# Macaron block: quantised feed-forward, Mamba selective scan, quantised feed-forward

A Trainium2 kernel in Tile, and a series of changes to it. Each change is traced through the code, then its result is given.

The kernel cuts each sequence into chunks of 512 tokens and runs five stages per chunk as Python generators: stage_f1 (first feed-forward), stage_m1 (convolution and projections), stage_z (gate), scan (sixteen states) and stage_out (output projection and second feed-forward). The list `work` interleaves the generators by sorted times, which fixes the order in which the code writes instructions. TensorE does matmuls and transposes into PSUM, ScalarE evaluates activations and evacuates PSUM, and VectorE and GpSimd do the elementwise work, with the recurrence on VectorE as `tensor_tensor_scan`. Scan states are accumulated into the DRAM tile `accd[s]` by DMAs with `accum_op=ALU.add` and read back by `load_y`. Semaphores come from the recorded accesses to each tile, the tiles of each SBUF tag in BUFS share a fixed number of slots, and `set_order` pins each engine's issue order from a cost model whose edges include the slot reuse.

## The inputs

The reference program's inputs, by name, type and shape:

~~~text
L0_attn_hidden_states: float32 [8, 1024, 256]
L0_attn_norm_w: float32 [256]
L0_attn_norm_b: float32 [256]
L0_attn_in_proj_w: float32 [256, 1024]
L0_attn_conv_w: float32 [512, 4]
L0_attn_conv_b: float32 [512]
L0_attn_x_proj_w: float32 [512, 96]
L0_attn_dt_proj_w: float32 [64, 512]
L0_attn_dt_proj_b: float32 [512]
L0_attn_A_log: float32 [512, 16]
L0_attn_D_param: float32 [512]
L0_attn_out_proj_w: float32 [512, 256]
L0_ffn_w_gate: float32 [704, 256]
L0_ffn_w_up: float32 [704, 256]
L0_ffn_w_down: float32 [256, 704]
~~~

## The kernel

This version passes the check below.

~~~python
import heapq
from collections import defaultdict
from contextlib import ExitStack
import concourse.bass as bass
import concourse.tile as tile
from concourse import mybir
from concourse._compat import with_exitstack
from concourse.masks import make_identity
F32 = mybir.dt.float32
BF16 = mybir.dt.bfloat16
I32 = mybir.dt.int32
AF = mybir.ActivationFunctionType
ALU = mybir.AluOpType
AX = mybir.AxisListType
ET = mybir.EngineType
PSUM = bass.MemoryType.PSUM
DRAM = bass.MemoryType.DRAM
P = 128
T = 512
T_F = -2.5
SPLIT = ((512, 512), (512, 512), (512, 512))
FIRST = ((-2.5, -1.2), (-1.3, 0.25))
ENDV = 0
T_M = -1.1
E_M = 0.2
T_Z = 0.5
PSP = (3, 2, 1)
PSM = ((0,), (1,), (2,), (2,), (0, 1), (1, 0, 1, 0, 2), (2, 1))
K_F = 4
K_M = 2
K_O = 5
HS = 2
HE = 2
KS = 1
KE = 1
W_T = ((0.01, 0.08, 0.085), (0.02, 0.09, 0.095), (0.15, 0.25, 0.3), 0.2)
BE = (0,)
CE = (1,)
BUFS = {
    'accd': 4, 'bcol': 2, 'big': 2, 'bu': 6, 'carry': 2, 'cbc': 2, 'cd': 4, 'da': 3, 'delta': 2,
    'duT': 4, 'h': 4, 'h2': 2, 'hnT': 2, 'ht': 1, 'mv': 4, 'ncar': 2, 'qm': 2, 'qr': 4, 'qs': 4,
    'rstd': 4, 'st': 4, 'sz': 1, 'szd': 4, 't2k': 3, 've': 2, 'x1d': 5, 'x4': 3,
    'xn': 2, 'xpad': 2, 'xpr': 1, 'xt': 2,
}
T_O = 0.1
XN = 2
HN = 2
DG = 2
YG = 2
CM = 1
ENG = {
    'hx': 'vector', 'hq': 'gpsimd', 'y': 'gpsimd', 'ud': 'gpsimd', 'du': 'gpsimd', 'xx':
    'gpsimd', 'xq': 'gpsimd', 'wx': 'gpsimd', 'wq': 'gpsimd',
}
NT = T // P
DM = 256
DI = 512
ND = DI // P
NS = 16
KC = 4
RK = 64
FF = 704
FH = FF // 2
NF = 6
BLK = 16
EPS = 1e-5
LO = [min(k * P, FF - P) for k in range(NF)]
QA = 1.296875 * 2**22
QC = (0.163 * 2**22) ** 0.5
WEIGHT = 0.04
LOOK = 60
PASSES = 7
TICK = 10240 / 3
PORT = 200
SLACK = 20000
WARM = 3060
BANK = 1 << 30
LAG = {
    (ET.DVE, ET.DVE): 127, (ET.DVE, ET.PE): 130, (ET.DVE, ET.Activation): 120, (ET.DVE, ET.Pool): 150,
    (ET.DVE, ET.SP): 150, (ET.Activation, ET.Activation): 140, (ET.Activation, ET.PE): 170,
    (ET.Activation, ET.DVE): 155, (ET.Activation, ET.Pool): 180, (ET.Activation, ET.SP): 180,
    (ET.Pool, ET.Pool): 105, (ET.Pool, ET.PE): 160, (ET.Pool, ET.Activation): 110,
    (ET.Pool, ET.DVE): 160, (ET.Pool, ET.SP): 160, (ET.PE, ET.PE): 0, (ET.PE, ET.DVE): 240,
    (ET.PE, ET.Activation): 220, (ET.PE, ET.Pool): 220, (ET.PE, ET.SP): 220,
}
def on_chip(a):
    return bass.MemoryType.DRAM not in str(getattr(a.bass_ap.tensor, "space", bass.MemoryType.DRAM))
def in_psum(a):
    return bass.MemoryType.PSUM in str(getattr(a.bass_ap.tensor, "space", ""))
def dims(a):
    return [tuple(d) for d in a.bass_ap.ap]
def size(a):
    n = 1
    for _, k in dims(a)[1:]:
        n *= k
    return n
def extent(a):
    t, d, off = a.bass_ap.tensor, dims(a), a.bass_ap.offset
    if in_psum(a):
        return t.name, 0, BANK
    if on_chip(a):
        row = 1
        for k in list(t.shape)[1:]:
            row *= k
        d, off = d[1:], off % row
    return t.name, off, off + sum(s * (k - 1) for s, k in d)
def price(i, outs, ins):
    kind, eng = type(i).__name__, i.engine
    n = max([size(a) for a in outs + ins] + [1])
    psum = bool(ins) and in_psum(ins[0])
    if kind == "InstDMACopy":
        nbytes = 4
        for _, k in dims(outs[0]):
            nbytes *= k
        return (920, nbytes / 185, 0, False) if eng == ET.Pool else (475, nbytes / 360, 0, False)
    if eng == ET.PE:
        cols = size(outs[0]) * (2 if i.is_transpose else 4)
        return cols / 2.4 + 6, 0, cols * dims(ins[0])[0][1] / P, False
    if eng == ET.Activation:
        hold = n / 1.2 + (51 if psum else 93) + 93 * sum(size(a) == 1 for a in ins[1:])
        return (hold + 2566, -1283, 0, False) if "Softplus" in str(i.func) else (hold, 0, 0, False)
    from_sbuf = sum(size(a) > 1 and on_chip(a) and not in_psum(a) for a in ins)
    if eng == ET.DVE:
        one = kind in ("InstTensorScalarPtr", "InstTensorCopy") and sum(size(a) > 1 for a in ins) == 1
        fast = one and from_sbuf == 1 and not in_psum(outs[0])
        scan = getattr(i, "is_tensor_tensor_scan", False)
        f = 6 if kind == "InstReciprocal" else 2 if scan else 0.5 if fast else 1
        return n * f / 0.96 + 69 + 61 * sum(size(a) == 1 for a in ins), 0, 0, fast or from_sbuf > 1
    port = from_sbuf > 0
    if kind == "InstTensorTensor" and "pow" in str(i.op):
        return 1045, 0, 0, port
    if kind == "InstTensorTensor":
        return n * (1.667 if dims(ins[1])[-1][0] == 0 else 2.106) + (148 if n > 16 else 100), 0, 0, port
    if kind == "InstTensorScalarPtr":
        slow = sum(size(a) == 1 for a in ins) > 1
        return (n * 4 + 190 if slow else n + 170), 0, 0, port
    return n + (38 if kind == "InstMemset" else 176), 0, 0, port
class Graph:
    def __init__(self, insts, tags, nbuf):
        self.insts = insts
        self.n = len(insts)
        self.eng = [i.engine for i in insts]
        self.engines = sorted(set(self.eng), key=str)
        self.dma = [type(i).__name__ == "InstDMACopy" for i in insts]
        self.cost = []
        pred = [{} for _ in insts]
        users, seen = defaultdict(list), defaultdict(list)
        def dep(x, y, full):
            if x != y:
                pred[x][y] = pred[x].get(y, False) or full
        for x, i in enumerate(insts):
            outs = [a for a in i.outs if hasattr(a, "bass_ap")]
            ins = [a for a in i.ins if hasattr(a, "bass_ap")]
            self.cost.append(price(i, outs, ins))
            writes = [extent(a) for a in outs]
            reads = [extent(a) for a in ins] + (writes if self.dma[x] else [])
            both = [(a, False) for a in reads] + [(a, True) for a in writes]
            for (name, lo, hi), w in both:
                for y, l, h, yw in seen[name]:
                    if (w or yw) and l <= hi and lo <= h:
                        dep(x, y, True)
                    elif hi == BANK and self.eng[x] == self.eng[y]:
                        dep(x, y, False)
            for name, lo, hi in writes:
                seen[name] = [q for q in seen[name] if not (lo <= q[1] and q[2] <= hi)]
            for (name, lo, hi), w in both:
                seen[name].append((x, lo, hi, w))
                users[name].append(x)
        for x in range(1, 12):
            for y in range(x):
                if self.eng[x] == self.eng[y]:
                    dep(x, y, False)
        tiles = defaultdict(list)
        for name, tag in tags:
            if users[name]:
                tiles[tag].append(users[name])
        for tag, uses in tiles.items():
            slots = []
            for k, u in enumerate(uses):
                for x in u[1:]:
                    dep(x, u[0], False)
                if k:
                    dep(u[0], uses[k - 1][0], False)
                if k < nbuf[tag]:
                    slots.append(u)
                else:
                    j = min(range(len(slots)), key=lambda j: max(slots[j]))
                    for y in slots[j]:
                        dep(u[0], y, True)
                    slots[j] = u
        self.succ = [[] for _ in insts]
        self.before = [[] for _ in insts]
        for x, p in enumerate(pred):
            for y, full in p.items():
                hold, late = self.cost[y][:2]
                d = 0 if not full else hold + late + (1560 if self.dma[y] else LAG[self.eng[y], self.eng[x]])
                self.succ[y].append((x, full, d))
                self.before[x].append((y, full, d))
    def paths(self):
        left = [len(p) for p in self.before]
        stack = [x for x in range(self.n) if not left[x]]
        order = []
        while stack:
            x = stack.pop()
            order.append(x)
            for y, _, _ in self.succ[x]:
                left[y] -= 1
                if not left[y]:
                    stack.append(y)
        path = [0.0] * self.n
        for x in reversed(order):
            path[x] = max([self.cost[x][0]] + [d + path[y] for y, _, d in self.succ[x]])
        return path
    def plan(self, prio, back=False):
        cost, eng = self.cost, self.eng
        look = 0 if back else LOOK
        free = dict.fromkeys(self.engines, 0.0)
        wait = {e: [] for e in self.engines}
        ready = {e: [] for e in self.engines}
        left = [len(p) for p in (self.succ if back else self.before)]
        at = [0.0] * self.n
        start = [0.0] * self.n
        order = []
        dma_free = 0.0
        held, holder = 0.0, None
        passed = defaultdict(float)
        for x in range(self.n):
            if not left[x]:
                heapq.heappush(wait[eng[x]], (0.0, x))
        for _ in range(self.n):
            t, k = min((free[e] if ready[e] else max(free[e], wait[e][0][0]), k)
                       for k, e in enumerate(self.engines) if ready[e] or wait[e])
            e = self.engines[k]
            while wait[e] and wait[e][0][0] <= t + look:
                x = heapq.heappop(wait[e])[1]
                heapq.heappush(ready[e], (prio[x], x))
            q = heapq.heappop(ready[e])
            x = q[1]
            if e == ET.DVE and cost[x][3] and holder != e and held > max(t, at[x]) + PORT:
                other = [r for r in ready[e] if not cost[r[1]][3] and r[0] < q[0] + SLACK]
                if other:
                    r = min(other)
                    ready[e].remove(r)
                    ready[e].append(q)
                    heapq.heapify(ready[e])
                    x = r[1]
            t = max(t, at[x])
            hold, late, cols, port = cost[x]
            if port:
                if holder != e:
                    t = max(t, held)
                held, holder = t + hold, e
            start[x] = t
            order.append(x)
            free[e] = t + hold
            more = 0.0
            if not back and e == ET.PE:
                if passed[t // TICK - 1] < WARM:
                    more = hold
                passed[(t + hold + more) // TICK] += cols
                free[e] += more
            elif not back and self.dma[x]:
                dma_free = max(t + hold + 650, dma_free) + late
                more = dma_free + 907 - (t + hold + 1560 + late)
            for y, full, d in (self.before if back else self.succ)[x]:
                if back:
                    v = t + max(0.0, d + hold - cost[y][0])
                else:
                    v = t + d + (more if full else 0.0)
                at[y] = max(at[y], v)
                left[y] -= 1
                if not left[y]:
                    heapq.heappush(wait[eng[y]], (at[y], y))
        return max(t + c[0] for t, c in zip(start, cost)), order, start
def set_order(tc, tags, nbuf):
    insts = [i for i in tc.nc.cur_bb.bb.instructions if type(i).__name__ != "BassTilePoolBoundary"]
    g = Graph(insts, tags, nbuf)
    path = g.paths()
    found = [g.plan([x - WEIGHT * path[x] for x in range(g.n)])]
    for _ in range(PASSES):
        total, _, start = g.plan([-s - c[0] for s, c in zip(found[-1][2], g.cost)], back=True)
        found.append(g.plan([total - s - c[0] for s, c in zip(start, g.cost)]))
    prev = {}
    for x in min(found, key=lambda f: f[0])[1]:
        e = g.eng[x]
        if e in prev:
            tc.add_manual_dep(insts[x], insts[prev[e]].name, mybir.DependencyInfo(
                mybir.DependencyClass.NoSync, mybir.DependencyReason.DATA), reason="issue order")
        prev[e] = x
@with_exitstack
def macaron(ctx: ExitStack, tc: tile.TileContext, x_in, norm_w, norm_b, in_w, conv_w,
            conv_b, xp_w, dt_w, dt_b, a_log, d_par, out_w, w_gate, w_up, w_down, out):
    nc = tc.nc
    NB, L, _ = x_in.shape
    chunks = []
    for b in range(NB):
        t = 0
        for n in SPLIT[0] if b == 0 else SPLIT[2] if b == NB - 1 else SPLIT[1]:
            chunks.append((b, t, n))
            t += n
    S = len(chunks)
    const = ctx.enter_context(tc.tile_pool(name="const", bufs=1))
    sb = ctx.enter_context(tc.tile_pool(name="sb", bufs=2))
    pools = [ctx.enter_context(tc.tile_pool(name=f"ps{i}", bufs=b, space=PSUM)) for i, b in enumerate(PSP)]
    psb = ctx.enter_context(tc.tile_pool(name="psb", bufs=8 - sum(PSP), space=PSUM))
    kind, turn = [0], [-1] * len(PSM)
    tags = []
    nbuf = {**BUFS, "nm": BUFS["rstd"], "nmean": BUFS["ve"], "psb": 8 - sum(PSP), **{f"ps{i}": b for i, b in enumerate(PSP)}}
    class Pool:
        def __init__(self, pool):
            self.p = pool
        def tile(self, *a, **k):
            t = self.p.tile(*a, **k)
            tags.append((t.name, k["tag"]))
            return t
    dr = ctx.enter_context(tc.tile_pool(name="dr", bufs=3, space=DRAM))
    sb, psb, dr = Pool(sb), Pool(psb), Pool(dr)
    pools = [Pool(q) for q in pools]
    def pst(shape, name):
        turn[kind[0]] += 1
        i = PSM[kind[0]][turn[kind[0]] % len(PSM[kind[0]])]
        t = pools[i].tile([P, 512], F32, tag=f"ps{i}", name=name)
        n = 1
        for k in shape[1:]:
            n *= k
        v = t[: shape[0], :n]
        if len(shape) == 3:
            v = v.rearrange("p (a b) -> p a b", a=shape[1])
        return v
    ident = const.tile([P, P], F32, name="ident")
    make_identity(nc, ident)
    mhalf = const.tile([P, NT], F32, name="mhalf")
    nc.gpsimd.memset(mhalf, -0.5)
    def cload(shape, src, name):
        t = const.tile(shape, F32, name=name)
        loads.append((t, src))
        return t
    loads = []
    def eng(what):
        return getattr(nc, ENG[what])
    inw = cload([P, 2, 2 * DI], in_w.rearrange("(c p) n -> p c n", p=P), "inw")
    xpw = cload([P, ND, RK + 2 * NS], xp_w.rearrange("(c p) n -> p c n", p=P), "xpw")
    dtw = cload([RK, DI], dt_w, "dtw")
    outw = cload([P, ND, DM], out_w.rearrange("(c p) n -> p c n", p=P), "outw")
    nw = cload([P, 2], norm_w.rearrange("(c p) -> p c", p=P), "nw")
    nb = cload([P, 2], norm_b.rearrange("(c p) -> p c", p=P), "nb")
    cw = cload([P, ND, KC], conv_w.rearrange("(c p) k -> p c k", p=P), "cw")
    cb = cload([P, ND], conv_b.rearrange("(c p) -> p c", p=P), "cb")
    dtb = cload([P, ND], dt_b.rearrange("(c p) -> p c", p=P), "dtb")
    dh = cload([P, ND], d_par.rearrange("(c p) -> p c", p=P), "dh")
    an = cload([P, ND, NS], a_log.rearrange("(c p) n -> p c n", p=P), "an")
    cdg = const.tile([P, ND, KC, P], F32, name="cdg")
    def prep_mamba():
        for t, src in loads:
            nc.sync.dma_start(t, src)
        nc.vector.tensor_scalar(outw, outw, 0.5, None, ALU.mult)
        nc.vector.tensor_scalar(dh, dh, 0.5, None, ALU.mult)
        nc.vector.tensor_scalar(nw, nw, (1.0 + EPS) ** -0.5, None, ALU.mult)
        for dc in range(ND):
            for k in range(KC):
                nc.scalar.activation(cdg[:, dc, k, :], ident, AF.Copy, scale=cw[:, dc, k : k + 1])
        nc.scalar.activation(an, an, AF.Exp)
        nc.vector.tensor_scalar(an, an, -1.0, None, ALU.mult)
        yield
    def quant(v, n, floor, mul0, mul1, tmp=None):
        p = v.shape[0]
        g = n // BLK
        if tmp is None:
            big = max(HN * FF, XN * DM)
            sc = sb.tile([P, big // BLK], F32, tag="qs", bufs=BUFS["qs"], name="q_sc")[:p, :g]
            rc = sb.tile([P, big // BLK], F32, tag="qr", bufs=BUFS["qr"], name="q_rc")[:p, :g]
            m = sb.tile([P, big], BF16, tag="qm", bufs=BUFS["qm"], name="q_m")[:p, :n]
        else:
            m, sc, rc = tmp[0][:, :n], tmp[1][:, :g], tmp[1][:, g : 2 * g]
        vb = v.rearrange("p (g k) -> p g k", k=BLK)
        nc.vector.tensor_reduce(sc, vb, AX.X, ALU.max, apply_absolute_value=True)
        nc.vector.tensor_scalar(sc, sc, 1.0 / 6.0, floor, ALU.mult, ALU.max)
        nc.vector.reciprocal(rc, sc)
        mul0.tensor_tensor(vb, vb, rc.unsqueeze(2).to_broadcast([p, g, BLK]), ALU.mult)
        nc.scalar.activation(m, v, AF.Square, scale=QC)
        nc.vector.scalar_tensor_tensor(v, m, QA, v, ALU.add, ALU.add)
        nc.vector.scalar_tensor_tensor(v, m, QA, v, ALU.add, ALU.subtract)
        mul1.tensor_tensor(vb, vb, sc.unsqueeze(2).to_broadcast([p, g, BLK]), ALU.mult)
    wg = const.tile([P, 2, FF], F32, name="wg")
    wu = const.tile([P, 2, FF], F32, name="wu")
    wdn = const.tile([P, NF, DM], F32, name="wdn")
    def prep_up(w, dst):
        wt = sb.tile([P, ND * T], F32, tag="h", bufs=BUFS["h"], name="w_ld")[:, : NF * DM].rearrange("p (r d) -> p r d", r=NF)
        n = FF - (NF - 1) * P
        nc.gpsimd.memset(wt[n:, NF - 1, :], 0.0)
        nc.sync.dma_start(wt[:, : NF - 1, :], w[: FF - n, :].rearrange("(r p) d -> p r d", p=P))
        nc.sync.dma_start(wt[:n, NF - 1, :], w[FF - n :, :])
        m = sb.tile([P, ND * T], F32, tag="big", bufs=BUFS["big"], name="w_m").bitcast(BF16)
        q = sb.tile([P, T], F32, tag="t2k", bufs=BUFS["t2k"], name="w_q")
        yield
        quant(wt.rearrange("p r d -> p (r d)"), NF * DM, 1e-12, eng('wx'), eng('wq'), (m, q))
        yield
        for r in range(NF):
            n = min(P, FF - r * P)
            pt = pst([P, 2, P], "w_t")
            for c in range(2):
                nc.tensor.transpose(pt[:, c, :n], wt[:n, r, c * P : (c + 1) * P], ident[:n, :n])
            nc.scalar.activation(dst[:, :, r * P : r * P + n], pt[:, :, :n], AF.Copy)
        yield
    def prep_down():
        wt = sb.tile([P, HN, FF], F32, tag="h2", bufs=BUFS["h2"], name="w_ld")
        nc.sync.dma_start(wt, w_down.rearrange("(r p) d -> p r d", p=P))
        yield
        quant(wt.rearrange("p r d -> p (r d)"), 2 * FF, 1e-12, eng('wx'), eng('wq'))
        yield
        for k in range(NF):
            pt = pst([P, 2, P], "w_t")
            for r in range(2):
                nc.tensor.transpose(pt[:, r, :], wt[:, r, LO[k] : LO[k] + P], ident)
            nc.scalar.activation(wdn[:, k, :].rearrange("p (r d) -> p r d", r=2), pt, AF.Copy)
        yield
    def ln_stats(x4, t0, t1, e):
        nt = t1 - t0
        st = sb.tile([P, NT, 6], F32, tag="st", bufs=BUFS["st"], name="bn_st")
        mv = sb.tile([P, NT, 2], F32, tag="mv", bufs=BUFS["mv"], name="bn_mv")
        v = sb.tile([P, NT], F32, tag="ve", bufs=BUFS["ve"], name="bn_ve")[:, :nt]
        m = sb.tile([P, NT], F32, tag="nmean", bufs=BUFS["ve"], name="bn_m")[:, :nt]
        y = sb.tile([P, NT], F32, tag="rstd", bufs=BUFS["rstd"], name="bn_y")[:, :nt]
        for i in range(nt):
            nc.vector.bn_stats(st[:, i, :], x4[:, t0 + i, :])
        for i in range(nt):
            nc.vector.bn_aggr(mv[:, i, :], st[:, i, :])
        nc.gpsimd.tensor_scalar(v, mv[:, :nt, 1], e, None, ALU.add)
        nc.gpsimd.tensor_tensor(y, v, mhalf[:, :nt], ALU.pow)
        nm = sb.tile([P, NT], F32, tag="nm", bufs=BUFS["rstd"], name="bn_nm")[:, :nt]
        nc.gpsimd.tensor_scalar(m, mv[:, :nt, 0], -1.0, None, ALU.mult)
        nc.gpsimd.tensor_tensor(nm, m, y, ALU.mult)
        return [(nm[:, i : i + 1], y[:, i : i + 1]) for i in range(nt)]
    def ffn_x(x4, nt, stats, t0):
        n = min(XN, nt - t0)
        if len(stats) == t0:
            stats += ln_stats(x4, t0, t0 + n, EPS)
        xn = sb.tile([P, XN, DM], F32, tag="xn", bufs=BUFS["xn"], name="f_xn")[:, :n]
        for j in range(n):
            b, r = stats[t0 + j]
            nc.scalar.activation(xn[:, j, :], x4[:, t0 + j, :], AF.Identity, bias=b, scale=r)
        quant(xn.rearrange("p a b -> p (a b)"), n * DM, 1e-12, eng('xx'), eng('xq'))
        for j0 in range(0, n, 2):
            pt = pst([P, 2, 2 * P], "f_pt")
            for j in range(2):
                for c in range(2):
                    nc.tensor.transpose(pt[:, c, j * P : (j + 1) * P], xn[:, j0 + j, c * P : (c + 1) * P], ident)
            xt = sb.tile([P, 2, 2 * P], F32, tag="xt", bufs=BUFS["xt"], name="f_xt")
            nc.scalar.activation(xt, pt, AF.Copy)
            for j in range(2):
                yield xt[:, :, j * P : (j + 1) * P]
    def ffn_h(xt, h2):
        for hf in range(2):
            pg = pst([P, FH], "f_pg")
            pu = pst([P, FH], "f_pu")
            for dst, w in ((pg, wg), (pu, wu)):
                for c in range(2):
                    nc.tensor.matmul(dst, xt[:, c, :], w[:, c, hf * FH : (hf + 1) * FH],
                                     start=(c == 0), stop=(c == 1))
            hh = h2[:, hf * FH : (hf + 1) * FH]
            nc.scalar.activation(hh, pg, AF.Tanh, scale=0.5)
            nc.vector.scalar_tensor_tensor(hh, hh, 1.0, pg, ALU.add, ALU.mult)
            nc.vector.tensor_tensor(hh, hh, pu, ALU.mult)
    def ffn_o(x4, h2, t, ht):
        if ht is None:
            ht = sb.tile([P, NF, P], F32, tag="ht", bufs=BUFS["ht"], name="f_ht")
        pa = pst([P, 4, P], "f_pa")
        for k in range(4):
            nc.tensor.transpose(pa[:, k, :], h2[:, k * P : (k + 1) * P], ident)
        nc.scalar.activation(ht[:, 0:4, :], pa, AF.Copy)
        pb = pst([P, 2, P], "f_pb")
        for k in range(4, NF):
            nc.tensor.transpose(pb[:, k - 4, :], h2[:, LO[k] : LO[k] + P], ident)
        nc.scalar.activation(ht[:, 4:NF, :], pb, AF.Copy)
        po = pst([P, DM], "f_po")
        for k in range(NF):
            p = k * P - LO[k]
            nc.tensor.matmul(po, ht[p:, k, :], wdn[p:, k, :], start=(k == 0), stop=(k == NF - 1))
        nc.vector.scalar_tensor_tensor(x4[:, t, :], po, 0.25, x4[:, t, :], ALU.mult, ALU.add)
    def ffn(x4, nt, muls, fine, hn_n):
        stats = [] if fine else ln_stats(x4, 0, nt, EPS)
        yield
        xts = list(ffn_x(x4, nt, stats, 0))
        yield
        hs = []
        hts = [None] * nt
        if fine:
            hts = []
            for t in range(0, nt, 2):
                two = sb.tile([P, ND * T], F32, tag="h", bufs=BUFS["h"], name="f_ht")[:, : 2 * NF * P]
                two = two.rearrange("p (t k n) -> p t k n", t=2, k=NF)
                hts += [two[:, 0], two[:, 1]]
        def out_of():
            h, t0 = hs.pop(0)
            for j in range(min(hn_n, nt - t0)):
                ffn_o(x4, h[:, j, :], t0 + j, hts[t0 + j])
                yield
        for t0 in range(0, nt, hn_n):
            n = min(hn_n, nt - t0)
            hn = sb.tile([P, HN, FF], F32, tag="h2", bufs=BUFS["h2"], name="f_h2")
            for j in range(n):
                ffn_h(xts[t0 + j], hn[:, j, :])
                yield
                if t0 + j + 1 == len(xts) < nt:
                    xts += ffn_x(x4, nt, stats, len(xts))
                    yield
            if hs:
                yield from out_of()
            quant(hn[:, :n].rearrange("p a b -> p (a b)"), n * FF, 2e-12, *muls)
            yield
            hs.append((hn, t0))
        yield from out_of()
    x1d, accd, szd, cd = {}, {}, {}, {}
    duT, delta, bcol = {}, {}, {}
    carry = {}
    xcar = [None]
    hnT_of, x4_of = {}, {}
    def tok(ap, s):
        b, t0, n = chunks[s]
        return ap[b, t0 : t0 + n, :].rearrange("(t p) d -> p t d", p=P)
    def stage_f1(s):
        nt = chunks[s][2] // P
        x4 = sb.tile([P, NT, DM], F32, tag="x4", bufs=BUFS["x4"], name="x4a")
        nc.sync.dma_start(x4[:, :nt], tok(x_in, s))
        yield
        yield from ffn(x4, nt, (eng('hx'), eng('hq')), s < KS, HS if s < KS else HN)
        x1d[s] = dr.tile([P, NT, DM], F32, tag="x1d", bufs=BUFS["x1d"], name="x1d")
        nc.sync.dma_start(x1d[s][:, :nt], x4[:, :nt])
        x4_of[s] = x4
    def stage_m1(s):
        n = chunks[s][2]
        nt = n // P
        first = chunks[s][1] == 0
        if s == 0:
            x4 = x4_of[0]
        else:
            x4 = sb.tile([P, NT, DM], F32, tag="x4", bufs=BUFS["x4"], name="x4c")
            nc.sync.dma_start(x4[:, :nt], x1d[s][:, :nt])
        yield
        fine = s < KS
        stats = [] if fine else ln_stats(x4, 0, nt, EPS * EPS / (1.0 + EPS))
        yield
        hnT = sb.tile([P, 2, T], F32, tag="hnT", bufs=BUFS["hnT"], name="m_hnT")
        hnT_of[s] = hnT
        for pr in range(nt // 2):
            hn = sb.tile([P, XN, DM], F32, tag="xn", bufs=BUFS["xn"], name="m_hn")[:, :2]
            pt = pst([P, 2, 2 * P], "m_pt")
            if fine:
                stats += ln_stats(x4, 2 * pr, 2 * pr + 2, EPS * EPS / (1.0 + EPS))
            for j in range(2):
                t = 2 * pr + j
                b, r = stats[t]
                nc.scalar.activation(hn[:, j, :], x4[:, t, :], AF.Identity, bias=b, scale=r)
                for c in range(2):
                    nc.tensor.transpose(pt[:, c, j * P : (j + 1) * P], hn[:, j, c * P : (c + 1) * P], ident)
            for c in range(2):
                nc.scalar.activation(hnT[:, c, 2 * pr * P : 2 * (pr + 1) * P], pt[:, c, :], AF.Identity,
                                     bias=nb[:, c : c + 1], scale=nw[:, c : c + 1])
            yield
        u2 = sb.tile([P, ND, T], F32, tag="big", bufs=BUFS["big"], name="m_u2")
        ncar = sb.tile([P, ND, KC - 1], F32, tag="ncar", bufs=BUFS["ncar"], name="m_car")
        for dc in range(ND):
            px = pst([P, n], "m_px")
            for c in range(2):
                nc.tensor.matmul(px, inw[:, c, dc * P : (dc + 1) * P], hnT[:, c, :n], start=(c == 0), stop=(c == 1))
            xp = sb.tile([P, T + KC - 1], F32, tag="xpad", bufs=BUFS["xpad"], name="m_xp")
            if first:
                nc.gpsimd.memset(xp[:, : KC - 1], 0.0)
            else:
                nc.gpsimd.tensor_copy(xp[:, : KC - 1], xcar[0][:, dc, :])
            nc.scalar.activation(xp[:, KC - 1 : KC - 1 + n], px, AF.Copy)
            nc.gpsimd.tensor_copy(ncar[:, dc, :], xp[:, n : n + KC - 1])
            pc = pst([P, n], "m_pc")
            for k in range(KC):
                nc.tensor.matmul(pc, cdg[:, dc, k, :], xp[:, k : k + n], start=(k == 0), stop=(k == KC - 1))
            xc = sb.tile([P, T], F32, tag="t2k", bufs=BUFS["t2k"], name="m_xc")[:, :n]
            nc.scalar.activation(xc, pc, AF.Identity, bias=cb[:, dc : dc + 1])
            nc.scalar.activation(pc, xc, AF.Tanh, scale=0.5)
            nc.vector.scalar_tensor_tensor(u2[:, dc, :n], pc, 1.0, xc, ALU.add, ALU.mult)
            yield
        xcar[0] = ncar
        pp = pst([RK + 2 * NS, n], "m_pp")
        for dc in range(ND):
            nc.tensor.matmul(pp, xpw[:, dc, :], u2[:, dc, :n], start=(dc == 0), stop=(dc == ND - 1))
        xpr = sb.tile([RK + 2 * NS, T], F32, tag="xpr", bufs=BUFS["xpr"], name="m_xpr")[:, :n]
        nc.scalar.activation(xpr, pp, AF.Copy, scale=0.5)
        cd[s] = dr.tile([1, NS * T], F32, tag="cd", bufs=BUFS["cd"], name="cd")
        nc.sync.dma_start(cd[s][:, : NS * n].rearrange("o (n t) -> (o n) t", n=NS), xpr[RK + NS : RK + 2 * NS, :])
        pb = pst([P, nt, RK + 2 * NS], "m_pb")
        for t in range(nt):
            nc.tensor.transpose(pb[:, t, :], xpr[:, t * P : (t + 1) * P], ident[: RK + 2 * NS, : RK + 2 * NS])
        bcol[s] = sb.tile([P, NT, NS], F32, tag="bcol", bufs=BUFS["bcol"], name="m_bc")
        nc.vector.tensor_scalar(bcol[s][:, :nt], pb[:, :, RK : RK + NS], 0.5, None, ALU.mult)
        yield
        dl = sb.tile([P, ND, T], F32, tag="delta", bufs=BUFS["delta"], name="m_delta")[:, :, :n]
        delta[s] = [dl[:, dc, :] for dc in range(ND)]
        for dc in range(ND):
            pd = pst([P, n], "m_pd")
            nc.tensor.matmul(pd, dtw[:, dc * P : (dc + 1) * P], xpr[:RK, :], start=True, stop=True)
            nc.scalar.activation(dl[:, dc, :], pd, AF.Identity, bias=dtb[:, dc : dc + 1])
        nc.scalar.activation(dl, dl, AF.Softplus)
        yield
        accd[s] = dr.tile([2, P, ND, T], F32, tag="accd", bufs=BUFS["accd"], name="accd")
        dg = 1 if fine else DG
        for d0 in range(0, ND, dg):
            d1 = slice(d0, d0 + dg)
            for dc in range(d0, d0 + dg):
                ud = sb.tile([P, T], F32, tag="t2k", bufs=BUFS["t2k"], name="m_ud")[:, :n]
                eng('ud').tensor_scalar(ud, u2[:, dc, :n], dh[:, dc : dc + 1], 1.0, ALU.mult, ALU.mult)
                nc.sync.dma_start(accd[s][0, :, dc, :n], ud)
            eng('du').tensor_tensor(u2[:, d1, :n], u2[:, d1, :n], dl[:, d1], ALU.mult)
        yield
        duT[s] = []
        for t in range(nt):
            pt = pst([P, DI], "m_dt")
            for dc in range(ND):
                nc.tensor.transpose(pt[:, dc * P : (dc + 1) * P], u2[:, dc, t * P : (t + 1) * P], ident)
            d = sb.tile([P, DI], F32, tag="duT", bufs=BUFS["duT"], name="m_duT")
            nc.scalar.activation(d, pt, AF.Copy)
            duT[s].append(d)
        yield
    def stage_z(s):
        n = chunks[s][2]
        szd[s] = dr.tile([P, ND, T], F32, tag="szd", bufs=BUFS["szd"], name="szd")
        for dc in range(ND):
            pz = pst([P, n], "m_pz")
            for c in range(2):
                nc.tensor.matmul(pz, inw[:, c, DI + dc * P : DI + (dc + 1) * P], hnT_of[s][:, c, :n],
                                 start=(c == 0), stop=(c == 1))
            th = sb.tile([P, T], F32, tag="t2k", bufs=BUFS["t2k"], name="m_tz")[:, :n]
            nc.scalar.activation(th, pz, AF.Tanh, scale=0.5)
            nc.vector.scalar_tensor_tensor(th, th, 1.0, pz, ALU.add, ALU.mult)
            nc.sync.dma_start(szd[s][:, dc, :n], th)
            yield
    y_of, last_h = {}, {}
    def load_y(s):
        n = chunks[s][2]
        y = sb.tile([P, ND, T], F32, tag="big", bufs=BUFS["big"], name="o_y")[:, :, :n]
        nc.sync.dma_start(y, accd[s][0, :, :, :n])
        nc.gpsimd.dma_start(y, accd[s][1, :, :, :n], accum_op=ALU.add)
        return y
    def stage_out(s):
        n = chunks[s][2]
        nt = n // P
        muls = (eng('hx'), eng('hq')) if s < S - ENDV else (nc.vector, nc.vector)
        x4 = sb.tile([P, NT, DM], F32, tag="x4", bufs=BUFS["x4"], name="x4b")
        nc.sync.dma_start(x4[:, :nt], x1d[s][:, :nt])
        y = y_of.pop(s) if s in y_of else load_y(s)
        yg = 1 if s in last_h else YG
        for dc in range(0, ND, yg):
            if s in last_h:
                for j in range(2):
                    nc.vector.tensor_tensor(y[:, dc, :], y[:, dc, :], last_h[s][j][:, dc, :], ALU.add)
            sz = sb.tile([P, YG, T], F32, tag="sz", bufs=BUFS["sz"], name="o_sz")[:, :yg, :n]
            nc.sync.dma_start(sz, szd[s][:, dc : dc + yg, :n])
            (eng('y') if s < S - KE else nc.vector).tensor_tensor(y[:, dc : dc + yg, :], y[:, dc : dc + yg, :], sz, ALU.mult)
        yield
        for t in range(nt):
            po = pst([P, DM], "o_po")
            for dc in range(ND):
                nc.tensor.matmul(po, y[:, dc, t * P : (t + 1) * P], outw[:, dc, :], start=(dc == 0), stop=(dc == ND - 1))
            nc.vector.tensor_tensor(x4[:, t, :], x4[:, t, :], po, ALU.add)
        yield
        yield from ffn(x4, nt, muls, s >= S - KE, HE if s >= S - KE else HN)
        nc.sync.dma_start(tok(out, s), x4[:, :nt])
    def scan_step(s, k, h):
        n = chunks[s][2]
        nt = n // P
        first = chunks[s][1] == 0
        bu_v = BE[S - 1 - s] if S - 1 - s < len(BE) else 0
        bu = []
        for t in range(nt):
            b = sb.tile([P, DI], F32, tag="bu", bufs=BUFS["bu"], name="s_bu")
            if t * bu_v % nt < bu_v:
                nc.vector.tensor_scalar(b, duT[s][t], bcol[s][:, t, k : k + 1], None, ALU.mult)
            else:
                nc.scalar.activation(b, duT[s][t], AF.Copy, scale=bcol[s][:, t, k : k + 1])
            bu.append(b)
        for dc in range(ND):
            da = sb.tile([P, T], F32, tag="da", bufs=BUFS["da"], name="s_da")[:, :n]
            nc.scalar.activation(da, delta[s][dc], AF.Exp, scale=an[:, dc, k : k + 1])
            pb = psb.tile([P, T], F32, tag="psb", name="s_pb")[:, :n]
            for t in range(nt):
                nc.tensor.transpose(pb[:, t * P : (t + 1) * P], bu[t][:, dc * P : (dc + 1) * P], ident)
            init = 0.0 if first else carry[chunks[s][0]][:, k, dc : dc + 1]
            nc.vector.tensor_tensor_scan(h[:, dc, :], da, pb, init, ALU.mult, ALU.add)
    def times_c(s, k, h, cbc):
        n = chunks[s][2]
        c_v = CE[S - 1 - s] if S - 1 - s < len(CE) else 0
        cm = 1 if s >= S - KE and k >= NS - 2 else CM
        for dc in range(0, ND, cm):
            hv = h[:, dc : dc + cm, :]
            eng_c = nc.vector if dc < c_v or cm < CM and k % 2 else nc.gpsimd
            eng_c.tensor_tensor(hv, hv, cbc.unsqueeze(1).to_broadcast([P, cm, n]), ALU.mult)
    def scan(s):
        n = chunks[s][2]
        if chunks[s][1] == 0:
            carry[chunks[s][0]] = sb.tile([P, NS, ND], F32, tag="carry", bufs=BUFS["carry"], name="s_carry")
        for k in range(0, NS, 2):
            cbc = sb.tile([P, 2, T], F32, tag="cbc", bufs=BUFS["cbc"], name="s_cbc")[:, :, :n]
            nc.sync.dma_start(cbc, cd[s][0:1, k * n : (k + 2) * n].rearrange("o (a t) -> o a t", a=2)
                              .partition_broadcast(P))
            if s >= S - KE and k == NS - 2:
                y_of[s] = load_y(s)
            last = s >= S - KE and k == NS - 2
            for j in range(2):
                h = sb.tile([P, ND, T], F32, tag="h", bufs=BUFS["h"], name="s_h")[:, :, :n]
                scan_step(s, k + j, h)
                if chunks[s][1] + n < L:
                    nc.gpsimd.tensor_copy(carry[chunks[s][0]][:, k + j, :], h[:, :, n - 1])
                times_c(s, k + j, h, cbc[:, j, :])
                if last:
                    last_h.setdefault(s, []).append(h)
                elif k + j == 1:
                    nc.sync.dma_start(accd[s][1, :, :, :n], h)
                else:
                    nc.gpsimd.dma_start(accd[s][j, :, :, :n], h, accum_op=ALU.add)
                yield
    work = []
    def spread(gen, t0, t1, n, kd=0):
        for i in range(n + 4):
            work.append((t0 + (t1 - t0) * min(i, n) / n, len(work), gen, kd))
    for gen, at in ((prep_up(w_gate, wg), W_T[0]), (prep_up(w_up, wu), W_T[1]), (prep_down(), W_T[2])):
        work += [(T_F + t, len(work), gen, 0) for t in at]
    work.append((T_F + W_T[3], len(work), prep_mamba(), 0))
    t0 = m1 = 0.0
    for s in range(S):
        d = chunks[s][2] / T
        pf, pm = (14, 11) if d == 1 else (8, 9)
        f0 = FIRST[s][0] if s < len(FIRST) else t0 + T_F
        m0 = FIRST[s][1] if s < len(FIRST) else max(t0 + T_M, m1)
        m1 = t0 - E_M if s < len(FIRST) else m0 + d * (t0 - E_M - m0)
        spread(stage_f1(s), f0, min(f0 + d, m0), pf, K_F if s < KS else 0)
        spread(stage_m1(s), m0, m1, pm, K_M if s < KS else 2)
        spread(stage_z(s), t0 + T_Z, t0 + T_Z + 0.5 * d, ND, 3)
        spread(scan(s), t0, t0 + d, NS)
        t0 += d
        spread(stage_out(s), t0 + T_O, t0 + T_O + d, pf + 3, K_O if s >= S - KE else 1)
    for _, _, gen, kind[0] in sorted(work, key=lambda w: w[:2]):
        next(gen, None)
    set_order(tc, tags, nbuf)
_INS = ['L0_attn_hidden_states', 'L0_attn_norm_w', 'L0_attn_norm_b', 'L0_attn_in_proj_w',
        'L0_attn_conv_w', 'L0_attn_conv_b', 'L0_attn_x_proj_w', 'L0_attn_dt_proj_w',
        'L0_attn_dt_proj_b', 'L0_attn_A_log', 'L0_attn_D_param', 'L0_attn_out_proj_w',
        'L0_ffn_w_gate', 'L0_ffn_w_up', 'L0_ffn_w_down']
def kernel(**inputs):
    import numpy as _np
    import concourse.bacc as _bacc
    import concourse.tile as _tile
    from concourse import mybir as _mybir
    from concourse.bass_utils import run_bass_kernel_spmd as _run
    nc = _bacc.Bacc("TRN2", target_bir_lowering=False, num_devices=1)
    arrays, args = {}, []
    for name in _INS:
        a = _np.ascontiguousarray(inputs[name])
        arrays[f"in_{name}_dram"] = a
        args.append(nc.dram_tensor(f"in_{name}_dram", a.shape, _mybir.dt.from_np(a.dtype), kind="ExternalInput").ap())
    shape = inputs['L0_attn_hidden_states'].shape
    args.append(nc.dram_tensor("out_0_dram", shape, _mybir.dt.float32, kind="ExternalOutput").ap())
    with _tile.TileContext(nc, schedule_with_timeline_sim=True) as tc:
        macaron(tc, *args)
    r = _run(nc, [arrays], core_ids=[0])
    return r.results[0]["out_0_dram"]
~~~

## The check

Each version is built for the chip and then run in the instruction-level simulator with its race detector on. The run must end, and the outputs must be finite and agree with the reference within bounds. A version can fail by a data race (a PSUM bank conflict among them), a semaphore race, a deadlock, NaN or inf, wrong values, a read of memory that it has not written, or a refusal by the build. The simulator fills memory that was never written with NaN and refuses most reads of bytes that still belong to an earlier tile. Tile gives a tile its slot at its first write; tiles of one tag take their slots in the order in which the code first writes them, while other ready work may be reordered; a deadlock over slots is found when the kernel is built.

## Change 1, to the kernel above

~~~diff
--- before.py
+++ after.py
@@ -385,7 +385,7 @@
     wu = const.tile([P, 2, FF], F32, name="wu")
     wdn = const.tile([P, NF, DM], F32, name="wdn")
     def prep_up(w, dst):
-        wt = sb.tile([P, ND * T], F32, tag="h", bufs=BUFS["h"], name="w_ld")[:, : NF * DM].rearrange("p (r d) -> p r d", r=NF)
+        wt = sb.tile([P, 2 * ND * T], F32, tag="h", bufs=BUFS["h"], name="w_ld")[:, : NF * DM].rearrange("p (r d) -> p r d", r=NF)
         n = FF - (NF - 1) * P
         nc.gpsimd.memset(wt[n:, NF - 1, :], 0.0)
         nc.sync.dma_start(wt[:, : NF - 1, :], w[: FF - n, :].rearrange("(r p) d -> p r d", p=P))
~~~

The change doubles the free size of the "w_ld" tile that prep_up takes under tag "h", from ND * T to 2 * ND * T, while the view cut from it stays NF * DM wide. Two things are to be checked: whether four "h" slots of the larger size fit in SBUF beside the other tiles, and whether quant and the transposes read only elements of wt that were written.

Tiles of one tag share slots sized to the largest tile of that tag. `wt` now asks for 2 * ND * T = 4,096 floats, 16,384 bytes per partition, so all four slots of `'h': 4` grow from 8,192 to 16,384 bytes, 65,536 together, although s_h and f_ht still ask for ND * T.

The other tags of pool sb, size rounded to 32 bytes times bufs, come to 137,536 bytes, among them "big" 16,384, "delta" 16,384, "x4" and "bu" 12,288 each and "h2" 11,264. The const pool, rounded the same way, holds 42,496 bytes. The Trainium skill's page "SBUF — State Buffer" gives about 208 KiB usable per partition, 212,992 bytes. That leaves 32,960 bytes for slots that need 65,536.

As to the reads, quant covers only the first NF * DM = 1,536 elements. With n = 64, the memset writes partitions 64 to 127 of block 5 and the two DMAs write blocks 0 to 4 and the other half of block 5. Nothing unwritten is read, but pool sb cannot be placed and the build stops.

Verdict: the build refuses it.

Result: the version was refused by the build.

~~~text
ValueError: Not enough space for pool "sb" with 198.3125 kb per partition, max_allocated=0 in MemoryType.SB. There was 166.34375 kb per partition left
  Pool allocated at kernel.py:303
  line 761, in kernel: macaron(tc, *args)
~~~

## Change 2, to the kernel above

~~~diff
--- before.py
+++ after.py
@@ -650,7 +650,7 @@
         for dc in range(0, ND, yg):
             if s in last_h:
                 for j in range(2):
-                    nc.vector.tensor_tensor(y[:, dc, :], y[:, dc, :], last_h[s][j][:, dc, :], ALU.add)
+                    nc.vector.tensor_tensor(y[:, dc, :], y[:, dc, :], last_h[s][:, j, dc, :], ALU.add)
             sz = sb.tile([P, YG, T], F32, tag="sz", bufs=BUFS["sz"], name="o_sz")[:, :yg, :n]
             nc.sync.dma_start(sz, szd[s][:, dc : dc + yg, :n])
             (eng('y') if s < S - KE else nc.vector).tensor_tensor(y[:, dc : dc + yg, :], y[:, dc : dc + yg, :], sz, ALU.mult)
@@ -702,20 +702,22 @@
                               .partition_broadcast(P))
             if s >= S - KE and k == NS - 2:
                 y_of[s] = load_y(s)
-            last = s >= S - KE and k == NS - 2
+            h = sb.tile([P, 2, ND, T], F32, tag="h", bufs=BUFS["h"], name="s_h")[:, :, :, :n]
             for j in range(2):
-                h = sb.tile([P, ND, T], F32, tag="h", bufs=BUFS["h"], name="s_h")[:, :, :n]
-                scan_step(s, k + j, h)
+                scan_step(s, k + j, h[:, j])
                 if chunks[s][1] + n < L:
-                    nc.gpsimd.tensor_copy(carry[chunks[s][0]][:, k + j, :], h[:, :, n - 1])
-                times_c(s, k + j, h, cbc[:, j, :])
-                if last:
-                    last_h.setdefault(s, []).append(h)
-                elif k + j == 1:
-                    nc.sync.dma_start(accd[s][1, :, :, :n], h)
-                else:
-                    nc.gpsimd.dma_start(accd[s][j, :, :, :n], h, accum_op=ALU.add)
-                yield
+                    nc.gpsimd.tensor_copy(carry[chunks[s][0]][:, k + j, :], h[:, j, :, n - 1])
+                times_c(s, k + j, h[:, j], cbc[:, j, :])
+                if j == 0:
+                    yield
+            if s >= S - KE and k == NS - 2:
+                last_h[s] = h
+            elif k == 0:
+                nc.gpsimd.dma_start(accd[s][0, :, :, :n], h[:, 0], accum_op=ALU.add)
+                nc.sync.dma_start(accd[s][1, :, :, :n], h[:, 1])
+            else:
+                nc.gpsimd.dma_start(accd[s][:, :, :, :n].rearrange("a p c t -> p a c t"), h, accum_op=ALU.add)
+            yield
     work = []
     def spread(gen, t0, t1, n, kd=0):
         for i in range(n + 4):
~~~

The change makes scan hold two states in one "h" tile of doubled size and, after the first pair, add both into accd[s] with one DMA. Two things are to be checked: whether each accumulating DMA reaches accd[s] only after the stores that initialise both its halves, and whether BUFS["h"] slots of the doubled size fit in SBUF with every other tile.

`stage_m1` stores ud into `accd[s][0, :, dc, :n]` for four values of dc. At k == 0, scan accumulates `h[:, 0]` into half 0 through nc.gpsimd and stores `h[:, 1]` into half 1 through nc.sync. From k = 2 one accumulating DMA names both halves. All are recorded accesses of one DRAM tile, so the k = 0 accumulate waits for the four ud stores, and the k = 2 DMA waits for both k = 0 DMAs. Both halves are initialised first.

The new tile `[P, 2, ND, T]` in F32 takes 2 * 4 * 512 * 4 = 16,384 bytes per partition. Slots take the size of the tag's largest tile, so w_ld and f_ht, still ND * T, also occupy slots of that size. BUFS keeps `'h': 4`, which makes 65,536 bytes. The remaining tags of sb need 137,536 bytes and const holds 42,496, a sum of 245,568. The Trainium skill's page "SBUF — State Buffer" puts the usable space at about 208 KiB, 212,992 bytes. Pool sb does not fit and the build refuses it.

Verdict: the build refuses it.

Result: the version was refused by the build.

~~~text
ValueError: Not enough space for pool "sb" with 198.3125 kb per partition, max_allocated=0 in MemoryType.SB. There was 166.34375 kb per partition left
  Pool allocated at kernel.py:303
  line 763, in kernel: macaron(tc, *args)
~~~

## Change 3, to the kernel above

~~~diff
--- before.py
+++ after.py
@@ -38,7 +38,7 @@
 CE = (1,)
 BUFS = {
     'accd': 4, 'bcol': 2, 'big': 2, 'bu': 6, 'carry': 2, 'cbc': 2, 'cd': 4, 'da': 3, 'delta': 2,
-    'duT': 4, 'h': 4, 'h2': 2, 'hnT': 2, 'ht': 1, 'mv': 4, 'ncar': 2, 'qm': 2, 'qr': 4, 'qs': 4,
+    'duT': 4, 'h': 2, 'h2': 2, 'hnT': 2, 'ht': 1, 'mv': 4, 'ncar': 2, 'qm': 2, 'qr': 4, 'qs': 4,
     'rstd': 4, 'st': 4, 'sz': 1, 'szd': 4, 't2k': 3, 've': 2, 'x1d': 5, 'x4': 3,
     'xn': 2, 'xpad': 2, 'xpr': 1, 'xt': 2,
 }
@@ -76,11 +76,11 @@
 WARM = 3060
 BANK = 1 << 30
 LAG = {
-    (ET.DVE, ET.DVE): 127, (ET.DVE, ET.PE): 130, (ET.DVE, ET.Activation): 120, (ET.DVE, ET.Pool): 150,
-    (ET.DVE, ET.SP): 150, (ET.Activation, ET.Activation): 140, (ET.Activation, ET.PE): 170,
+    (ET.DVE, ET.DVE): 127, (ET.DVE, ET.PE): 205, (ET.DVE, ET.Activation): 180, (ET.DVE, ET.Pool): 150,
+    (ET.DVE, ET.SP): 150, (ET.Activation, ET.Activation): 140, (ET.Activation, ET.PE): 255,
     (ET.Activation, ET.DVE): 155, (ET.Activation, ET.Pool): 180, (ET.Activation, ET.SP): 180,
     (ET.Pool, ET.Pool): 105, (ET.Pool, ET.PE): 160, (ET.Pool, ET.Activation): 110,
-    (ET.Pool, ET.DVE): 160, (ET.Pool, ET.SP): 160, (ET.PE, ET.PE): 0, (ET.PE, ET.DVE): 240,
+    (ET.Pool, ET.DVE): 160, (ET.Pool, ET.SP): 160, (ET.PE, ET.PE): 0, (ET.PE, ET.DVE): 220,
     (ET.PE, ET.Activation): 220, (ET.PE, ET.Pool): 220, (ET.PE, ET.SP): 220,
 }
 def on_chip(a):
@@ -112,7 +112,7 @@
         nbytes = 4
         for _, k in dims(outs[0]):
             nbytes *= k
-        return (920, nbytes / 185, 0, False) if eng == ET.Pool else (475, nbytes / 360, 0, False)
+        return (1080 if eng == ET.Pool else 475), nbytes / 360, 0, False
     if eng == ET.PE:
         cols = size(outs[0]) * (2 if i.is_transpose else 4)
         return cols / 2.4 + 6, 0, cols * dims(ins[0])[0][1] / P, False
@@ -385,7 +385,7 @@
     wu = const.tile([P, 2, FF], F32, name="wu")
     wdn = const.tile([P, NF, DM], F32, name="wdn")
     def prep_up(w, dst):
-        wt = sb.tile([P, ND * T], F32, tag="h", bufs=BUFS["h"], name="w_ld")[:, : NF * DM].rearrange("p (r d) -> p r d", r=NF)
+        wt = sb.tile([P, 2 * ND * T], F32, tag="h", bufs=BUFS["h"], name="w_ld")[:, : NF * DM].rearrange("p (r d) -> p r d", r=NF)
         n = FF - (NF - 1) * P
         nc.gpsimd.memset(wt[n:, NF - 1, :], 0.0)
         nc.sync.dma_start(wt[:, : NF - 1, :], w[: FF - n, :].rearrange("(r p) d -> p r d", p=P))
@@ -485,11 +485,9 @@
         hs = []
         hts = [None] * nt
         if fine:
-            hts = []
-            for t in range(0, nt, 2):
-                two = sb.tile([P, ND * T], F32, tag="h", bufs=BUFS["h"], name="f_ht")[:, : 2 * NF * P]
-                two = two.rearrange("p (t k n) -> p t k n", t=2, k=NF)
-                hts += [two[:, 0], two[:, 1]]
+            hts = sb.tile([P, 2 * ND * T], F32, tag="h", bufs=BUFS["h"], name="f_ht")[:, : nt * NF * P]
+            hts = hts.rearrange("p (t k n) -> p t k n", t=nt, k=NF)
+            hts = [hts[:, t] for t in range(nt)]
         def out_of():
             h, t0 = hs.pop(0)
             for j in range(min(hn_n, nt - t0)):
@@ -650,7 +648,7 @@
         for dc in range(0, ND, yg):
             if s in last_h:
                 for j in range(2):
-                    nc.vector.tensor_tensor(y[:, dc, :], y[:, dc, :], last_h[s][j][:, dc, :], ALU.add)
+                    nc.vector.tensor_tensor(y[:, dc, :], y[:, dc, :], last_h[s][:, j, dc, :], ALU.add)
             sz = sb.tile([P, YG, T], F32, tag="sz", bufs=BUFS["sz"], name="o_sz")[:, :yg, :n]
             nc.sync.dma_start(sz, szd[s][:, dc : dc + yg, :n])
             (eng('y') if s < S - KE else nc.vector).tensor_tensor(y[:, dc : dc + yg, :], y[:, dc : dc + yg, :], sz, ALU.mult)
@@ -702,20 +700,22 @@
                               .partition_broadcast(P))
             if s >= S - KE and k == NS - 2:
                 y_of[s] = load_y(s)
-            last = s >= S - KE and k == NS - 2
+            h = sb.tile([P, 2, ND, T], F32, tag="h", bufs=BUFS["h"], name="s_h")[:, :, :, :n]
             for j in range(2):
-                h = sb.tile([P, ND, T], F32, tag="h", bufs=BUFS["h"], name="s_h")[:, :, :n]
-                scan_step(s, k + j, h)
+                scan_step(s, k + j, h[:, j])
                 if chunks[s][1] + n < L:
-                    nc.gpsimd.tensor_copy(carry[chunks[s][0]][:, k + j, :], h[:, :, n - 1])
-                times_c(s, k + j, h, cbc[:, j, :])
-                if last:
-                    last_h.setdefault(s, []).append(h)
-                elif k + j == 1:
-                    nc.sync.dma_start(accd[s][1, :, :, :n], h)
-                else:
-                    nc.gpsimd.dma_start(accd[s][j, :, :, :n], h, accum_op=ALU.add)
-                yield
+                    nc.gpsimd.tensor_copy(carry[chunks[s][0]][:, k + j, :], h[:, j, :, n - 1])
+                times_c(s, k + j, h[:, j], cbc[:, j, :])
+                if j == 0:
+                    yield
+            if s >= S - KE and k == NS - 2:
+                last_h[s] = h
+            elif k == 0:
+                nc.gpsimd.dma_start(accd[s][0, :, :, :n], h[:, 0], accum_op=ALU.add)
+                nc.sync.dma_start(accd[s][1, :, :, :n], h[:, 1])
+            else:
+                nc.gpsimd.dma_start(accd[s][:, :, :, :n].rearrange("a p c t -> p a c t"), h, accum_op=ALU.add)
+            yield
     work = []
     def spread(gen, t0, t1, n, kd=0):
         for i in range(n + 4):
~~~

The change doubles every "h" tile, halves BUFS["h"] to 2, pairs scan states and their accumulating DMA, merges the fine path's f_ht tiles, and edits LAG and the DMA price. Two things are to be checked: whether each "h" tile can get one of two slots without waiting on work ordered behind it, and whether the rearranged accd[s] matches h element for element.

The "h" tiles are first written in this order: w_ld for w_gate, w_ld for w_up, f_ht of stage_f1(0), eight s_h per scan, f_ht of stage_out(S - 1). prep_up's transposes sort at T_F + 0.085 and T_F + 0.095, while f_ht appears from T_F + 3/14. stage_f1(0) ends at -1.5 and scan(0) starts at 0. A pair's copies, products and DMA are written before the pair two places on. The adds on last_h stand in stage_out's first step, ahead of its f_ht. Every slot wait therefore points at earlier work, and Graph carries the same edges with nbuf["h"] = 2. Two slots of 16,384 bytes take 32,768, equal to four of 8,192.

`accd[s]` is [2, P, ND, T]; the rearrange gives [P, 2, ND, n], the shape of h. Element h[p, j, c, t] goes to accd[s][j, p, c, t], each once. The k == 0 branch initialises half 1, and load_y sums both halves. `last_h[s][:, j, dc, :]` is [128, 512], like `y[:, dc, :]`. The merged f_ht view takes 4 * 6 * 128 = 3,072 of its tile's 4,096 floats. LAG and price feed only the times in paths and plan, and plan's order keeps every edge of Graph.

Verdict: it passes the check.

Result: the version passed the check.

## Change 4, on top of change 3

~~~diff
--- before.py
+++ after.py
@@ -485,9 +485,11 @@
         hs = []
         hts = [None] * nt
         if fine:
-            hts = sb.tile([P, 2 * ND * T], F32, tag="h", bufs=BUFS["h"], name="f_ht")[:, : nt * NF * P]
-            hts = hts.rearrange("p (t k n) -> p t k n", t=nt, k=NF)
-            hts = [hts[:, t] for t in range(nt)]
+            hts = []
+            for t in range(0, nt, 2):
+                two = sb.tile([P, ND * T], F32, tag="h", bufs=BUFS["h"], name="f_ht")[:, : 2 * NF * P]
+                two = two.rearrange("p (t k n) -> p t k n", t=2, k=NF)
+                hts += [two[:, 0], two[:, 1]]
         def out_of():
             h, t0 = hs.pop(0)
             for j in range(min(hn_n, nt - t0)):
~~~

The change makes the fine path of ffn take one "h" tile of ND * T for every two token tiles in place of a single tile for all of them. Two things are to be checked: whether both f_ht tiles can obtain the two "h" slots without a circular wait with w_ld, s_h or last_h, and whether each hts view stays inside its tile and apart from the others.

fine holds only in stage_f1(0) and stage_out(S - 1), and with nt = 4 each now takes two "h" tiles, first written in ffn_o for t = 0 and t = 2. In stage_f1(0) the slots hold the two w_ld tiles, whose last readers, prep_up's transposes, sort at T_F + 0.085 and T_F + 0.095, ahead of the first ffn_h at T_F + 3/14. scan(0) starts at 0, after stage_f1(0) has ended at -1.5. In stage_out(S - 1) the slots hold the k = 12 pair, released by its accumulating DMA, and last_h, released by the eight adds. Those adds stand before ffn and need only y and last_h. No wait points at later work, so no circle exists.

`two` has ND * T = 2,048 floats, and the view takes 2 * NF * P = 1,536. `two[:, 0]` covers elements 0 to 767 and `two[:, 1]` covers 768 to 1,535, so the four hts are disjoint. ffn_o writes blocks 0 to 3 and 4 to 5 on all partitions before the matmuls read them. s_h still sets the slot at 16,384 bytes, so the footprint stays 32,768.

Verdict: it passes the check.

Result: the version passed the check.
